# A change to a kernel

A Trainium2 kernel in raw Bass. Each change is traced through the code before it is run; then its result is given, and at the end why.

## The inputs

From the reference program:

~~~python
kernel_name = 'mk_decoder_postln_d1_seqx_r8_cb0b83'
~~~

The reference program's inputs, by name, type and shape:

~~~text
x: float32 [4, 256, 256]
ctx_1024: float32 [4, 256, 128]
L0_attn_Wq: float32 [2048, 256]
L0_attn_Wk: float32 [2048, 256]
L0_attn_Wv: float32 [2048, 256]
L0_attn_Wa: float32 [2048, 256]
L0_attn_ba: float32 [2048]
L0_attn_Wb: float32 [16, 256]
L0_attn_bb: float32 [16]
L0_attn_Wg: float32 [2048, 256]
L0_attn_Wo: float32 [256, 2048]
L0_attn_qc_w: float32 [2048, 1, 4]
L0_attn_qc_b: float32 [2048]
L0_attn_kc_w: float32 [2048, 1, 4]
L0_attn_kc_b: float32 [2048]
L0_attn_vc_w: float32 [2048, 1, 4]
L0_attn_vc_b: float32 [2048]
L0_attn_ln_g: float32 [128]
L0_attn_ln_b: float32 [128]
L0_xattn_in_proj_w: float32 [256, 128]
L0_xattn_conv_w: float32 [256, 1, 4]
L0_xattn_conv_b: float32 [256]
L0_xattn_x_proj_w: float32 [40, 256]
L0_xattn_dt_proj_w: float32 [256, 8]
L0_xattn_dt_proj_b: float32 [256]
L0_xattn_A_log: float32 [256, 16]
L0_xattn_D: float32 [256]
L0_ffn_w1: float32 [1024, 256]
L0_ffn_w2: float32 [1024, 256]
L0_ffn_w3: float32 [256, 1024]
~~~

## The kernel

This version passes the check below. Parts that the changes do not touch are left out, as marked.

~~~python
from contextlib import ExitStack
import numpy as np
import concourse.bass as bass
from concourse import mybir
ALU = mybir.AluOpType
ACT = mybir.ActivationFunctionType
F32 = mybir.dt.float32
BF16 = mybir.dt.bfloat16
AX = mybir.AxisListType.X
P = 128
B, S, HID = 4, 256, 256
T = B * S
H, D = 16, 128
SCALE = D ** -0.5
HG = 4
G = H // HG
NB = HG * B
KT = HID // P
TAPS = 4
EPS = 1e-5
N8 = S // 8
N = 16
BC = 2 * N
SPLIT = 6
NV = 3 * TAPS + 4
def flat(ap):
    return ap.rearrange("p s b -> p (s b)") if len(ap.shape) == 3 else ap.rearrange("p k s b -> p k (s b)")
def lowbit(n):
    return n & -n
RING = 6
def plan_attention():
    steps, grams, merges = [], [("block", 0)], []
    ahead, within = [], []
    for n in range(N8):
        mid = 8 * (n + 1)
        if mid < S:
            merges += [(mid, q) for q in range(lowbit(mid) // 8)]
    taken = done = 0
    for n in range(N8):
        mid = 8 * (n + 1)
        steps.append((mid - 4, 4, 0))
        if mid == S:
            break
        ng = lowbit(mid) // 8
        until = min(len(merges), done + RING)
        until = min(until, max(taken + 3, done + ng))
        ahead.append(list(range(taken, until)))
        taken = until
        grams += [("merge", j) for j in ahead[-1]] + [("block", n + 1)]
        within.append([])
        for q in range(ng):
            steps.append((mid, lowbit(mid), q))
            done += 1
            if taken < min(done + RING, len(merges)) and merges[taken][0] == mid:
                within[-1].append(taken)
                grams.append(("merge", taken))
                taken += 1
            else:
                within[-1].append(None)
    return steps, grams, merges, ahead, within
STEPS, GRAMS, MERGES, AHEAD, WITHIN = plan_attention()
STEP = {s: i for i, s in enumerate(STEPS)}
GRAM = {g: i for i, g in enumerate(GRAMS)}
MERGE = {a: j for j, a in enumerate(MERGES)}
def merge_step(j):
    mid, q = MERGES[j]
    return STEP[(mid, lowbit(mid), q)]
def gram_taker(g):
    return "vec" if g[0] == "block" else "act"
def taken_by(i):
    e = gram_taker(GRAMS[i])
    return e, sum(gram_taker(g) == e for g in GRAMS[:i + 1])
def masked_by_pool(j):
    return lowbit(MERGES[j][0]) <= 16
def pool_masks(j):
    return sum(masked_by_pool(i) for i in range(j + 1))
RESCALE = []
for _n in range(N8):
    if _n:
        RESCALE.append(8 * _n + 4)
    _mid = 8 * (_n + 1)
    if _mid < S and lowbit(_mid) != _mid:
        RESCALE.append(_mid)
Y_ORDER = [(half, b) for half in range(S // P) for b in range(B)]
RESCALED = {mid: i + 1 for i, mid in enumerate(RESCALE)}
def free(ap, offset, dims):
    return bass.AP(ap.tensor, ap.offset + offset, [ap.ap[0]] + dims)
def pairs(t, hl):
    return t[:, :, hl * B:hl * B + B].rearrange("p s b -> p b s")
def columns(block, m, q):
    return block.rearrange("p s b -> p (s b)")[:, q::m // 8]
def attention(nc, ctx, d, sb, sem, bank, c):
    xT = sb("xT", [P, KT, T])
    wall = sb("wall", [P, HG, 4, KT, D])
    wg = sb("wg", [P, HG, KT, D])
    wbT = sb("wbT", [P, KT, 3 * BC])
    vec = sb("vec", [P, HG, NV])
    bb = sb("bb", [P, 1])
    beta = sb("beta", [P, T], BF16)
    pick = sb("pick", [P, HG], BF16)
    wo = sb("wo", [P, HG, HID])
    lnv = sb("lnv", [P, 2])
    K = sb("K", [P, S, NB])
    KQ = sb("KQ", [P, 2, S, NB])
    W = sb("W", [P, S, NB])
    A = sb("A", [P, S, NB])
    RP = sb("RP", [P, 2, S, NB])
    V = sb("V", [P, NB * S + 64])
    V4 = sb("V4", [P, 8, NB])
    E = sb("E", [P, 2, 2, 4, 4 * NB])
    C5 = sb("C5", [P, 2, 2, 5 * NB])
    GH = sb("GH", [P, 2, 2, 4, 4, NB])
    pend = sb("pend", [P, 2, 2, 2, 4 * NB])
    tmp = sb("tmp", [P, 4, NB])
    prod = sb("prod", [P, 8, 4, NB])
    red = sb("red", [P, 2, 4 * NB])
    gm8 = sb("gm8", [P, 2, 2, 8 * NB])
    gmM = sb("gmM", [P, RING, 256])
    VT = sb("VT", [P, 2, P])
    tot = {m: sb(f"tot{m}", [P, S // m, NB]) for m in (4, 8, 16, 32, 64, 128)}
    tot[2] = RP[:, 0, 0:S // 2, :]
    yacc, cst = c.x1, c.cst
    Vr = V[:, 0:NB * S].rearrange("p (s b) -> p s b", b=NB)
    Kf, Of = (t.rearrange("p s b -> p (s b)") for t in (K[:, :, :], RP[:, 1]))
    RAW = B * (S + TAPS - 1)
    raw = [V[:, i * RAW:(i + 1) * RAW].rearrange("p (b s) -> p b s", b=B) for i in range(2)]
    sq = [RP[:, 0].rearrange("p s b -> p (s b)")[:, i * 512:(i + 1) * 512] for i in range(2)]
    sd = V
    b_rest = Kf[:, 0:T]
    b_part = Kf[:, T:T + T // 2].bitcast(BF16)
    BD, GM, TR, RR = bank[0:2], bank[2:4], bank[4:6], bank[6:8]
    PJ = [GM[0], GM[1], TR[0], TR[1]]
    bands = c.ps[:, 0:2 * 512].rearrange("p (x k u f) -> p x k u f", x=2, k=2, u=4)
    bandps = [t[:, :].rearrange("p (k u f) -> p k u f", k=2, u=4) for t in BD]
    s_in = sem("inputs_loaded")
    s_wts = sem("weights_loaded")
    s_late = sem("late_weights_loaded")
    s_arr = sem("engines_arrived")
    s_go = sem("next_group")
    names = ["proj_done", "proj_taken", "conv_done", "silu_done", "decay_ready", "beta_ready",
             "kq_ready", "w_ready", "pads_zero", "gram_done", "gram_vec", "gram_act", "gram_pool", "band_done",
             "gh_ready", "decays_ready", "v4_ready", "v_ready", "turn_done", "turned",
             "merge_done", "merged", "rescaled", "o_ready", "mean_done", "centred", "squared",
             "var_done", "ln_ready", "std_ready", "scaled", "affine_done", "norm_ready", "gate_done", "gate_ready", "y_done", "y_added",
             "dve_step", "pool_step", "affine_ready", "picked"]
    q = {n: sem(n) for n in names}
    s_x1 = sem("x1_step")
    s_x1s = sem("x1_std")
    s_const = sem("constants_set")
    s_bproj, s_braw, s_bsplit = sem("beta_projected"), sem("beta_raw"), sem("beta_split")
    c.s_x1, c.s_go = s_x1, s_go
    all_group_sems = [q[n] for n in names]
    NA = 2 * HG * 2
    def item_of(j):
        if j < NA:
            return j // 4, 3 + (j // 2) % 2, j % 2
        j -= NA
        return j // 6, 2 - (j // 2) % 3, j % 2
    NJ = 5 * HG * 2
    def sync_prog(sp):
        sp.dma_start(xT[:, :, :], d["xT"].rearrange("(k p) t -> p k t", p=P)).then_inc(s_in, 16)
        sp.dma_start(wbT[:, :, :], d["wbT"].rearrange("(k p) h -> p k h", p=P)).then_inc(s_in, 16)
        sp.dma_start(bb[0:3 * BC, :], d["bb"]).then_inc(s_in, 16)
        sp.dma_start(lnv[:, :], d["lnv"]).then_inc(s_in, 16)
        sp.dma_start(cst[:, :], d["cst"]).then_inc(s_in, 16)
        def load_projections(g):
            sp.dma_start(wall[:, :, :, :, :], d["wall"][g]).then_inc(s_wts, 16)
        def load_vectors(g):
            sp.dma_start(vec[:, :, :], d["vec"][g]).then_inc(s_wts, 16)
        def group(g, last):
            sp.dma_start(wg[:, :, :, :], d["wg"][g]).then_inc(s_late, 16)
            sp.dma_start(wo[:, :, :], d["wo"][g]).then_inc(s_late, 16)
            if not last:
                sp.wait_ge(q["proj_done"], NJ)
                load_projections(g + 1)
# ... lines 176 to 187 left out
        with sp.Fori(0, G - 1) as g:
            group(g, False)
        group(G - 1, True)
    def group_end(eng, g):
        eng.drain().then_inc(s_arr, 1)
        eng.wait_ge(s_go, g + 2)
    def pe_prog(pe):
# ... lines 195 to 198 left out
        for half in range(2):
            for kt in range(KT):
                mm = pe.matmul(BD[half][0:3 * BC, :], wbT[:, kt, :], xT[:, kt, 512 * half:512 * half + 512],
                               start=(kt == 0), stop=(kt == KT - 1))
            mm.then_inc(s_bproj, 1)
        pe.wait_ge(s_go, 1)
        with pe.Fori(0, G) as g:
            for j in range(NJ):
# ... lines 207 to 209 left out
                if mat < 4:
                    for kt in range(KT):
                        mm = pe.matmul(PJ[j % 4][:, :], wall[:, hl, mat, kt, :],
                                       xT[:, kt, 512 * half:512 * half + 512],
                                       start=(kt == 0), stop=(kt == KT - 1))
                else:
                    pe.wait_ge(s_bsplit, SPLIT)
                    pe.wait_ge(q["picked"], 1)
                    mm = pe.matmul(PJ[j % 4][:, :], pick[0:3 * BC, hl:hl + 1].broadcast_to([3 * BC, P]),
                                   beta[0:3 * BC, 512 * half:512 * half + 512], start=True, stop=True)
                mm.then_inc(q["proj_done"], 1)
            pe.wait_ge(q["proj_taken"], NJ)
            pe.wait_ge(q["kq_ready"], HG)
            pe.wait_ge(q["silu_done"], 3 * HG)
            def gram(i):
                kind, at = GRAMS[i]
                if i >= 2:
                    e, k = taken_by(i - 2)
                    pe.wait_ge(q["gram_" + e], k)
                mid, qi = (8 * at, 0) if kind == "block" else MERGES[at]
                m = 8 if kind == "block" else lowbit(mid)
                tau = mid if kind == "block" else mid - m
                kk = columns(K[:, tau:tau + m, :], m, qi)
                qq = KQ[:, :, mid:mid + m, qi::m // 8]
                out = GM[i % 2][:, 0:256].rearrange("p (k t b) -> p k t b", k=2, t=m)
                pe.matmul(out, kk, qq, start=True, stop=True).then_inc(q["gram_done"], 1)
            def band(n):
                pe.wait_ge(q["gram_vec"], n + 1)
                if n:
                    pe.wait_ge(q["gh_ready"], n)
                for x in range(2):
                    for u in range(4):
                        mm = pe.matmul(bandps[x][:, :, u, NB * u:],
                                       cst[:, SEL + 4 * x + u:SEL + 4 * x + u + 1].broadcast_to([P, P]),
                                       gm8[:, n % 2, :, NB * (4 * x + u):NB * (4 * x + 4)],
                                       start=(u == 0), stop=(u == 3), skip_group_check=True)
                mm.then_inc(q["band_done"], 1)
            def turn(s):
                mid, m, qi = STEPS[s]
                if m == 4:
                    pe.wait_ge(q["v4_ready"], mid // 8 + 1)
                    src = columns(V4[:, :, :], 8, 0)
                else:
                    if qi == 0:
                        pe.wait_ge(q["v_ready"], mid // 8)
                    src = columns(Vr[:, mid - m:mid, :], m, qi)
                if s >= 2:
                    pe.wait_ge(q["turned"], s - 1)
                pe.transpose(TR[s % 2][:, 0:P], src, ident).then_inc(q["turn_done"], 1)
            def merge(s):
                mid, m, qi = STEPS[s]
                pe.wait_ge(q["turned"], s + 1)
                if s >= 2:
                    pe.wait_ge(q["merged"], s - 1)
                if m == 4:
                    n = mid // 8
                    rhs = gm8[:, n % 2, :, 4 * NB:]
                    out = RR[s % 2][:, 0:8 * NB].rearrange("p (k f) -> p k f", k=2)
                else:
                    j = MERGE[(mid, qi)]
                    if masked_by_pool(j):
                        pe.wait_ge(q["gram_pool"], pool_masks(j))
                    else:
                        pe.wait_ge(q["gram_act"], j + 1)
                    rhs, out = gmM[:, j % RING, :], RR[s % 2][:, 0:256]
                pe.matmul(out, VT[:, s % 2, :], rhs, start=True, stop=True)\
                  .then_inc(q["merge_done"], 1)
            gram(0)
            band(0)
            for n in range(N8):
                if n + 1 < N8:
                    for j in AHEAD[n]:
                        gram(GRAM[("merge", j)])
                    gram(GRAM[("block", n + 1)])
                s = STEP[(8 * n + 4, 4, 0)]
                turn(s)
                merge(s)
                if n + 1 < N8:
                    band(n + 1)
                    mid = 8 * (n + 1)
                    ng = lowbit(mid) // 8
                    s0 = STEP[(mid, lowbit(mid), 0)]
                    turn(s0)
                    for i in range(ng):
                        if i + 1 < ng:
                            turn(s0 + i + 1)
                        merge(s0 + i)
                        if WITHIN[n][i] is not None:
                            gram(GRAM[("merge", WITHIN[n][i])])
            pe.wait_ge(s_late, 32)
            for j in range(2 * HG):
                if j >= 2:
                    pe.wait_ge(q["gate_ready"], j - 1)
                elif j == 0:
                    pe.wait_ge(q["turned"], len(STEPS))
                for kt in range(KT):
                    mm = pe.matmul(TR[j % 2][:, :], wg[:, j // 2, kt, :],
                                   xT[:, kt, 512 * (j % 2):512 * (j % 2) + 512],
                                   start=(kt == 0), stop=(kt == KT - 1))
                mm.then_inc(q["gate_done"], 1)
            pe.wait_ge(q["o_ready"], N8)
            def mean(i):
                if i >= 2:
                    pe.wait_ge(q["centred"], i - 1)
                pe.matmul(BD[i % 2][:, :], ones, Of[:, 512 * i:512 * i + 512],
                          start=True, stop=True).then_inc(q["mean_done"], 1)
            def var(i):
                pe.wait_ge(q["squared"], i + 1)
                if i >= 2:
                    pe.wait_ge(q["ln_ready"], i - 1)
                pe.matmul(GM[i % 2][:, :], ones, sq[i % 2],
                          start=True, stop=True).then_inc(q["var_done"], 1)
            mean(0)
            for i in range(8):
                if i < 7:
                    mean(i + 1)
                var(i)
            pe.wait_ge(q["merged"], len(STEPS))
            for i, (half, b_) in enumerate(Y_ORDER):
                pe.wait_ge(q["norm_ready"], 4 * half + 4)
                if i >= 2:
                    pe.wait_ge(q["y_added"], i - 1)
                for hl in range(HG):
                    mm = pe.matmul(RR[i % 2][:, 0:HID], RP[:, 1, P * half:P * half + P, hl * B + b_],
                                   wo[:, hl, :], start=(hl == 0), stop=(hl == HG - 1))
                mm.then_inc(q["y_done"], 1)
            group_end(pe, g)
    def act_prog(act):
        act.wait_ge(s_in, 16 * 5)
        act.wait_ge(s_const, 2)
        act.wait_ge(s_bproj, 2)
        b2 = c.ps[0:3 * BC, 0:2 * 512]
        act.activation(b_rest[0:3 * BC, :], b2, ACT.Sigmoid, bias=bb[0:3 * BC, :]).then_inc(s_braw, 1)
        act.activation(beta[0:3 * BC, :], b2, ACT.Sigmoid, bias=bb[0:3 * BC, :]).then_inc(s_braw, 1)
        act.wait_ge(s_go, 1)
        with act.Fori(0, G) as g:
            act.wait_ge(q["pads_zero"], 1)
            for j in range(NA):
                hl, mat, half = item_of(j)
                act.wait_ge(q["proj_done"], j + 1)
                dst = pairs(A[:, :, :] if mat == 3 else KQ[:, 0], hl)[:, 2 * half:2 * half + 2, :]
                ps = PJ[j % 4][:, :].rearrange("p (b s) -> p b s", b=2)
                if mat == 3:
                    act.activation(dst, ps, ACT.Sigmoid, bias=vec[:, hl, NV - 1:NV])\
                       .then_inc(q["proj_taken"], 1)
                else:
                    act.copy(dst, ps).then_inc(q["proj_taken"], 1)
            def silu(i):
                hl, mat = i // 3, 2 - i % 3
                act.wait_ge(q["conv_done"], i + 1)
                dst = conv_dst(hl, mat)
                act.activation(dst, dst, ACT.Silu, bias=vec[:, hl, 3 * TAPS + mat:3 * TAPS + mat + 1])\
                   .then_inc(q["silu_done"], 1)
            for j in range(NA, NJ):
                hl, mat, half = item_of(j)
                i = (j - NA) // 2
                act.wait_ge(q["proj_done"], j + 1)
                if i >= 2 and half == 0:
                    act.wait_ge(q["conv_done"], i - 1)
                ps = PJ[j % 4][:, :].rearrange("p (b s) -> p b s", b=2)
                act.copy(raw[i % 2][:, 2 * half:2 * half + 2, TAPS - 1:], ps)\
                   .then_inc(q["affine_ready"], 1)
                act.activation(conv_dst(hl, mat)[:, 2 * half:2 * half + 2, :], ps, ACT.Copy,
                               scale=vec[:, hl, TAPS * mat + 3:TAPS * mat + 4])\
                   .then_inc(q["proj_taken"], 1)
                if half == 1 and i >= 1:
                    silu(i - 1)
            silu(3 * HG - 1)
            def gram_out(j):
                m = lowbit(MERGES[j][0])
                nb = P // m
                i = GRAM[("merge", j)]
                act.wait_ge(q["gram_done"], i + 1)
                if j >= RING:
                    act.wait_ge(q["merge_done"], merge_step(j - RING) + 1)
                if masked_by_pool(j):
                    act.copy(gmM[:, j % RING, :], GM[i % 2][:, 0:256]).then_inc(q["gram_act"], 1)
                    return
                for b_ in range(nb):
                    src = GM[i % 2][:, 0:256].rearrange("p (f b) -> p f b", b=nb)[:, :, b_]
                    dst = gmM[:, j % RING, :].rearrange("p (f b) -> p f b", b=nb)[:, :, b_]
                    keep = SCALE if m == 128 else cst[:, KEEP[m] + b_:KEEP[m] + b_ + 1]
                    ins = act.activation(dst, src, ACT.Copy, scale=keep)
                ins.then_inc(q["gram_act"], 1)
            def grams_out(js):
                for j in js:
                    gram_out(j)
            def turn_out(s):
                act.wait_ge(q["turn_done"], s + 1)
                if s >= 2:
                    act.wait_ge(q["merge_done"], s - 1)
                act.copy(VT[:, s % 2, :], TR[s % 2][:, 0:P]).then_inc(q["turned"], 1)
            for n in range(N8):
# ... lines 403 to 420 left out
            for i in range(8 + 1):
                if i < 8:
                    act.wait_ge(q["centred"], i + 1)
                    if i >= 2:
                        act.wait_ge(q["var_done"], i - 1)
                    act.activation(sq[i % 2], Of[:, 512 * i:512 * i + 512], ACT.Square)\
                       .then_inc(q["squared"], 1)
                if i:
                    act.wait_ge(q["var_done"], i)
# ... lines 430 to 442 left out
    def conv_dst(hl, mat):
        return pairs([KQ[:, 1], K[:, :, :], W[:, :, :]][mat], hl)
    def dve_prog(dve):
        mask8 = cst[:, 128:384]
        cnt = [0]
        def step(ins):
            ins.then_inc(q["dve_step"], 1)
            cnt[0] += 1
        def done():
            dve.wait_ge(q["dve_step"], cnt[0])
# ... lines 453 to 461 left out
        with dve.Fori(0, G) as g:
            cnt[0] = 0
            for i in range(3 * HG):
                hl, mat = i // 3, 2 - i % 3
                dve.wait_ge(q["proj_taken"], NA + 2 * i + 2)
                dve.wait_ge(q["affine_ready"], 2 * i + 2)
                dst = conv_dst(hl, mat)
                for k in range(TAPS - 1):
                    ins = dve.scalar_tensor_tensor(out=dst, in0=raw[i % 2][:, :, k:k + S],
                                                   scalar=vec[:, hl, TAPS * mat + k:TAPS * mat + k + 1],
                                                   in1=dst, op0=ALU.mult, op1=ALU.add)
                    if k < TAPS - 2:
                        step(ins)
# ... lines 475 to 482 left out
            def mask_block(n):
                dve.wait_ge(q["gram_done"], GRAM[("block", n)] + 1)
                if n >= 2:
                    dve.wait_ge(q["merge_done"], STEP[(8 * (n - 2) + 4, 4, 0)] + 1)
                dve.tensor_tensor(gm8[:, n % 2].rearrange("p k f -> p (k f)"),
                                  GM[GRAM[("block", n)] % 2][:, 0:256], mask8, ALU.mult)\
                   .then_inc(q["gram_vec"], 1)
            def weigh_keys(n):
                dve.wait_ge(q["band_done"], n + 1)
                dve.wait_ge(q["decays_ready"], n + 1)
                step(dve.tensor_tensor(GH[:, 0].rearrange("p x u t b -> p x u (t b)")[:, :, 0:3, NB:],
                                       bands[:, :, 0, 0:3, NB:], E[:, n % 2, :, 0:3, 0:3 * NB], ALU.mult))
            def weigh_queries(n):
                dve.tensor_tensor(GH[:, 1].rearrange("p x u t b -> p x (u t b)"),
                                  bands[:, :, 1].rearrange("p x u f -> p x (u f)"),
                                  E[:, n % 2].rearrange("p x u f -> p x (u f)"), ALU.mult)\
                   .then_inc(q["gh_ready"], 1)
            def solve4(n, x):
                t = 8 * n + 4 * x
                r = n % 2
                if (n, x) != (0, 0):
                    c5 = free(C5[:, r, x, 0:1], 0, [[NB, 2], [1, 4 * NB]])
                    step(dve.tensor_tensor(pend[:, r, x], flat(RP[:, :, t:t + 4, :]), c5, ALU.mult))
                    done()
                    w4 = flat(W[:, t:t + 4, :])
                    step(dve.tensor_tensor(w4, w4, pend[:, r, x, 0], ALU.add))
                    done()
                else:
                    step(dve.memset(pend[:, r, x], 0.0))
                for u in range(3):
                    k = 3 - u
                    step(dve.tensor_tensor(tmp[:, 0:k, :], GH[:, 0, x, u, u + 1:4, :],
                                           W[:, t + u:t + u + 1, :].broadcast_to([P, k, NB]), ALU.mult))
                    done()
                    rest = flat(W[:, t + u + 1:t + 4, :])
                    step(dve.tensor_tensor(rest, rest, flat(tmp[:, 0:k, :]), ALU.add))
                    done()
            def to_end(dst, n, x):
                t = 8 * n + 4 * x
                return dve.tensor_tensor(dst, W[:, t:t + 4, :], E[:, n % 2, x, :, 3 * NB:], ALU.mult)
            def weigh_outputs(n):
                uu = free(W[:, 8 * n:8 * n + 1, :], 0, [[NB, 8], [0, 4], [1, NB]])
                step(dve.tensor_tensor(prod[:, :, :, :],
                                       GH[:, 1].rearrange("p x u t b -> p (x u) t b"), uu, ALU.mult))
            def sum_outputs():
                step(dve.tensor_reduce(red[:, :, :], prod[:, :, :, :].rearrange("p (x u) t b -> p x (t b) u", x=2),
                                       AX, ALU.add))
            def outputs(n):
                t = 8 * n
                dve.tensor_tensor(RP[:, 1, t:t + 8, :].rearrange("p (x t) b -> p x (t b)", x=2),
                                  red[:, :, :], pend[:, n % 2, :, 1], ALU.add).then_inc(q["o_ready"], 1)
            def take(s):
                mid, m, qi = STEPS[s]
                dve.wait_ge(q["merge_done"], s + 1)
                if m == 4:
                    dst = flat(RP[:, :, mid:mid + 4, :])
                    src = RR[s % 2][:, 0:8 * NB].rearrange("p (k f) -> p k f", k=2)
                else:
                    dst = RP[:, :, mid:mid + m, qi::m // 8]
                    src = RR[s % 2][:, 0:256].rearrange("p (k t b) -> p k t b", k=2, t=m)
                if mid in RESCALED:
                    dve.wait_ge(q["rescaled"], RESCALED[mid])
                    dve.tensor_tensor(dst, dst, src, ALU.add).then_inc(q["merged"], 1)
                else:
                    dve.tensor_copy(dst, src).then_inc(q["merged"], 1)
            mask_block(0)
            weigh_keys(0)
            done()
            for n in range(N8):
                if n:
                    dve.wait_ge(q["merged"], STEP[(8 * n, lowbit(8 * n), 0)] + lowbit(8 * n) // 8)
                solve4(n, 0)
                if n >= 1:
                    dve.wait_ge(q["merge_done"], STEP[(8 * n - 4, 4, 0)] + 1)
                to_end(V4[:, 0:4, :], n, 0).then_inc(q["v4_ready"], 1)
                if n + 1 < N8:
                    mask_block(n + 1)
                weigh_queries(n)
                if n:
                    outputs(n - 1)
                s = STEP[(8 * n + 4, 4, 0)]
                take(s)
                dve.wait_ge(q["merged"], s + 1)
                solve4(n, 1)
                mid = 8 * (n + 1)
                if mid < S:
                    step(to_end(Vr[:, mid - 4:mid, :], n, 1))
                    ins = dve.tensor_tensor(Vr[:, mid - 8:mid - 4, :], V4[:, 0:4, :],
                                            tot[4][:, 2 * n + 1:2 * n + 2, :].broadcast_to([P, 4, NB]),
                                            ALU.mult)
                    m = 8
                    while mid % (2 * m) == 0:
                        step(ins)
                        done()
                        reg = Vr[:, mid - 2 * m:mid - m, :]
                        ins = dve.tensor_tensor(reg, reg, tot[m][:, mid // m - 1:mid // m, :]
                                                .broadcast_to([P, m, NB]), ALU.mult)
                        m *= 2
                    ins.then_inc(q["v_ready"], 1)
                dve.wait_ge(q["gh_ready"], n + 1)
                weigh_outputs(n)
                if mid < S:
                    weigh_keys(n + 1)
                done()
                sum_outputs()
                if mid < S:
                    for i in range(lowbit(mid) // 8):
                        take(STEP[(mid, lowbit(mid), i)])
            done()
            outputs(N8 - 1)
            def centre(i):
                o = Of[:, 512 * i:512 * i + 512]
                dve.wait_ge(q["mean_done"], i + 1)
                dve.tensor_tensor(o, o, BD[i % 2][:, :], ALU.subtract).then_inc(q["centred"], 1)
            def scale(i):
                o = Of[:, 512 * i:512 * i + 512]
                dve.wait_ge(q["std_ready"], i + 1)
                dve.wait_ge(q["centred"], i + 1)
                dve.tensor_tensor(o, o, sd[:, 512 * i:512 * i + 512], ALU.mult).then_inc(q["scaled"], 1)
            def gate(i):
                o = Of[:, 512 * i:512 * i + 512]
                dve.wait_ge(q["affine_done"], i + 1)
                dve.wait_ge(q["gate_ready"], 8)
                dve.tensor_tensor(o, o, Kf[:, 512 * i:512 * i + 512], ALU.mult).then_inc(q["norm_ready"], 1)
            for i in range(8):
                centre(i)
# ... lines 609 to 614 left out
            for i, (half, b_) in enumerate(Y_ORDER):
                yt = yacc[:, 2 * b_ + half, :]
                dve.wait_ge(q["y_done"], i + 1)
                dve.tensor_tensor(yt, yt, RR[i % 2][:, 0:HID], ALU.add).then_inc(q["y_added"], 1)
            group_end(dve, g)
        layernorm(dve, c, s_x1, s_x1s, yacc)
    def pool_prog(pool):
        mask8, mask16 = cst[:, 128:384], cst[:, 384:640]
        cnt = [0]
        def step(ins):
            ins.then_inc(q["pool_step"], 1)
            cnt[0] += 1
            pool.wait_ge(q["pool_step"], cnt[0])
# ... lines 628 to 635 left out
        with pool.Fori(0, G) as g:
# ... lines 637 to 639 left out
            ins.then_inc(q["pads_zero"], 1)
            pool.tensor_copy(pick[0:3 * BC, :], cst[0:3 * BC, bass.ds(g * HG + PICK, HG)])\
                .then_inc(q["picked"], 1)
            pool.wait_ge(q["proj_taken"], NA)
# ... lines 644 to 647 left out
            for hl in range(HG):
                pool.wait_ge(q["silu_done"], 3 * hl + 1)
                w = pairs(W[:, :, :], hl)
                pool.tensor_tensor(w, w, pairs(KQ[:, 0], hl), ALU.mult).then_inc(q["w_ready"], 1)
            def decays(n):
                if n >= 2:
                    pool.wait_ge(q["v_ready"], n - 1)
                r = n % 2
                e, c5, a = E[:, r, 0, 0, 0:1], C5[:, r, 0, 0:1], A[:, 0, 0:1]
                t0 = 8 * n
                def pair(off, k):
                    return free(e, off * NB, [[256, 2], [64 + NB, k], [1, NB]])
                def dec(off, k):
                    return free(a, (t0 + off) * NB, [[4 * NB, 2], [NB, k], [1, NB]])
                step(pool.tensor_copy(pair(1, 3), dec(1, 3)))
                step(pool.tensor_tensor(pair(2, 2), pair(1, 2), dec(2, 2), ALU.mult))
                step(pool.tensor_tensor(pair(3, 1), pair(2, 1), dec(3, 1), ALU.mult))
                pool.tensor_tensor(free(c5, NB, [[5 * NB, 2], [NB, 4], [1, NB]]),
                                   free(e, 0, [[256, 2], [NB, 4], [1, NB]]),
                                   free(a, t0 * NB, [[4 * NB, 2], [0, 4], [1, NB]]), ALU.mult)\
                    .then_inc(q["decays_ready"], 1)
            def rescale(mid):
                m = lowbit(mid)
                par = mid - m
                pool.wait_ge(q["merged"], STEP[(par, lowbit(par), 0)] + max(1, lowbit(par) // 8))
                reg = RP[:, :, mid:mid + m, :]
                t = free(tot[m][:, par // m:par // m + 1, :], 0, [[0, 2], [0, m], [1, NB]])
                ins = pool.tensor_tensor(reg, reg, t, ALU.mult)
                ins.then_inc(q["rescaled"], 1)
            def mask_merges(js):
                for j in js:
                    if masked_by_pool(j):
                        pool.wait_ge(q["gram_act"], j + 1)
                        pool.tensor_tensor(gmM[:, j % RING, :], gmM[:, j % RING, :],
                                           mask8 if lowbit(MERGES[j][0]) == 8 else mask16, ALU.mult)\
                            .then_inc(q["gram_pool"], 1)
            decays(0)
            for n in range(N8):
                if n:
                    rescale(8 * n + 4)
                if n + 1 < N8:
                    decays(n + 1)
                mid = 8 * (n + 1)
                if mid in RESCALED and mid < S:
                    rescale(mid)
                if n + 1 < N8:
                    mask_merges(AHEAD[n])
            group_end(pool, g)
    s_pm = sem("pool_memsets")
    return sync_prog, pe_prog, act_prog, dve_prog, pool_prog, s_in, s_x1, s_x1s
def split_rows(dve, parts, rest, part, signal):
    n = 0
    def step(ins):
        nonlocal n
        ins.then_inc(signal, 1)
        n += 1
        dve.wait_ge(signal, n)
    mid, low = slice(BC, 2 * BC), slice(2 * BC, 3 * BC)
    dve.tensor_tensor(rest[mid, :], rest[mid, :], parts[mid, :], ALU.subtract).then_inc(signal, 1)
    n += 1
    step(dve.tensor_tensor(rest[low, :], rest[low, :], parts[low, :], ALU.subtract))
    dve.tensor_copy(parts[mid, :], rest[mid, :]).then_inc(signal, 1)
    n += 1
    step(dve.tensor_copy(part[low, :], rest[low, :]))
    step(dve.tensor_tensor(rest[low, :], rest[low, :], part[low, :], ALU.subtract))
    dve.tensor_copy(parts[low, :], rest[low, :]).then_inc(signal, 1)
def layernorm(dve, c, s_step, s_std, y):
    n = 0
    def step(ins):
        nonlocal n
        ins.then_inc(s_step, 1)
        n += 1
        dve.wait_ge(s_step, n)
# ... lines 721 to 733 left out
LN_STEPS = 2 * (T // P)
LN_ALL = LN_STEPS + 1 + T // P
DM = 128
R = 8
ET = HID // P
MV = TAPS + 3 + N
FF = 4 * HID
FT = FF // P
NT = T // P
MAGIC = 1.5 * 2.0 ** 23
LOG1P = [1.0 / (2 * k + 1) for k in range(1, 7)]
def mamba(nc, d, sb, sem, bank, c):
    ctxT = sb("ctxT", [P, T])
    winT = sb("winT", [P, HID])
    xpT = sb("xpT", [P, ET, R + 3 * BC])
    dtT = sb("dtT", [P, HID])
    mv = sb("mvec", [P, ET, MV])
# ... lines 751 to 753 left out
    parts = sb("m_parts", [P, T], BF16)
    pick = sb("m_pick", [P, BC], BF16)
    dt = sb("m_dt", [P, ET * T])
    e = sb("m_e", [P, ET * T])
# ... lines 758 to 765 left out
    rest = s2[:, 0:T]
    part = s[:, 0:T // 2].bitcast(BF16)
    hC = sb("m_hC", [P, 2, T])
    zs = sb("m_zs", [P, NT, HID])
# ... lines 770 to 774 left out
    NIN = 5
    def loads(sp):
        sp.dma_start(ctxT[:, :], d["ctxT"]).then_inc(q["m_in"], 16)
        sp.dma_start(winT[:, :], d["winT"]).then_inc(q["m_in"], 16)
        sp.dma_start(xpT[:, :, :], d["xpT"].rearrange("(k p) r -> p k r", p=P)).then_inc(q["m_in"], 16)
        sp.dma_start(dtT[0:R, :], d["dtT"]).then_inc(q["m_in"], 16)
        sp.dma_start(mv[:, :, :], d["mvec"]).then_inc(q["m_in"], 16)
# ... lines 782 to 790 left out
        for cols, rows, first in ((slice(R, R + 3 * BC), 3 * BC, 4), (slice(0, R), R, 6)):
# ... lines 792 to 824 left out
    def act_prog(act, weight_sums):
# ... lines 826 to 835 left out
        for et in range(ET):
            act.wait_ge(q["m_conv"], et + 1)
            act.activation(u[:, et], u[:, et], ACT.Silu, bias=mv[:, et, TAPS:TAPS + 1])\
               .then_inc(q["m_u_ready"], 1)
        act.copy(pick[0:3 * BC, :], c.cst[0:3 * BC, PICK:PICK + BC]).then_inc(q["m_bc_raw"], 1)
        act.wait_ge(q["m_xd_done"], 2)
        act.copy(rest[0:3 * BC, :], c.ps[0:3 * BC, 4 * 512:6 * 512]).then_inc(q["m_bc_raw"], 1)
        act.copy(parts[0:3 * BC, :], c.ps[0:3 * BC, 4 * 512:6 * 512]).then_inc(q["m_bc_raw"], 1)
        act.wait_ge(q["m_xd_done"], 4)
        for half in range(2):
# ... lines 846 to 870 left out
    def dve_prog(dve):
        cnt = [0]
        def step(ins):
            ins.then_inc(q["m_step"], 1)
            cnt[0] += 1
            dve.wait_ge(q["m_step"], cnt[0])
# ... lines 877 to 885 left out
        for et in range(ET):
            dve.wait_ge(q["m_u_ready"], et + 1)
            dve.tensor_scalar(y[:, et * T:(et + 1) * T], uf[:, et * T:(et + 1) * T],
                              mv[:, et, TAPS + 2:TAPS + 3], None, ALU.mult).then_inc(q["m_hC_free"], 1)
        dve.wait_ge(q["m_bc_raw"], 3)
        split_rows(dve, parts, rest, part, q["m_parts_ready"])
# ... lines 892 to 903 left out
        dve.scalar_tensor_tensor(out=dt[:, :], in0=e[:, :], scalar=2.0, in1=dt[:, :],
                                 op0=ALU.mult, op1=ALU.add).then_inc(q["m_dt_ready"], 1)
        dve.tensor_scalar(negA[:, :], negA[:, :], -1.0, None, ALU.mult).then_inc(q["m_dt_ready"], 1)
        dve.wait_ge(q["m_dt_ready"], 2)
        dve.tensor_tensor(du[:, :], dt[:, :], uf, ALU.mult).then_inc(q["m_du"], 1)
# ... lines 909 to 913 left out
        with dve.Fori(0, ET) as et:
            def inputs(n):
                k = n % 2
                dve.wait_ge(q["m_b_done"], et * N + (n + 1))
                dve.tensor_tensor(dBu[:, k], du[:, bass.ds(et * T, T)], c.ps[:, 2048 * k:2048 * k + T], ALU.mult)\
                   .then_inc(q["m_dBu"], 1)
            dve.wait_ge(q["m_dA_free"], et * N + 2)
            inputs(0)
            for n in range(N):
# ... lines 923 to 926 left out
                dve.tensor_tensor_scan(out=h[:, k], data0=dA[:, k].rearrange("p b s -> p (b s)"), data1=dBu[:, k],
                                       initial=0.0, op0=ALU.mult, op1=ALU.add).then_inc(q["m_dA_free"], 1)
                if n + 1 < N:
                    if n:
# ... lines 931 to 948 left out
    def pool_prog(pool):
        pool.memset(raw[:, :, :, 0:TAPS - 1], 0.0).then_inc(q["m_pads"], 1)
        pool.wait_ge(q["m_hC_free"], 2)
        with pool.Fori(0, ET) as et:
            for n in range(N):
                pool.wait_ge(q["m_hC"], et * N + (n + 3))
                pool.sem_inc(q["m_seen"], 1)
                ys = y[:, bass.ds(et * T, T)]
                pool.tensor_tensor(ys, ys, hC[:, n % 2], ALU.add).then_inc(q["m_acc"], 1)
                pool.wait_ge(q["m_acc"], et * N + (n + 1))
                pool.sem_inc(q["m_hC_free"], 1)
    return loads, pe_prog, act_prog, dve_prog, pool_prog
def ffn(nc, d, sb, sem, bank, c):
# ... lines 962 to 984 left out
    TP = bank[4][:, :].bitcast(BF16)
    def loads(sp):
        sp.dma_start(wf["w1"][:, :].rearrange("p (k f) -> p k f", k=KT),
                     d["w1T"].rearrange("(k p) f -> p k f", p=P)).then_inc(q["w"], 16)
        sp.dma_start(wf["w2"][:, :].rearrange("p (k f) -> p k f", k=KT),
                     d["w2T"].rearrange("(k p) f -> p k f", p=P)).then_inc(q["w"], 16)
        sp.dma_start(wf["w3"][:, :].rearrange("p (k f) -> p k f", k=FT),
                     d["w3T"].rearrange("(k p) f -> p k f", p=P)).then_inc(q["w"], 16)
    def w_act(act):
        act.wait_ge(q["w"], 48)
        for i, k in enumerate(("w1", "w2", "w3")):
            if i:
                act.wait_ge(q["wsum"], i)
            act.activation(junk, wf[k][:, :], ACT.Abs, accum_out=wsum[:, i:i + 1]).then_inc(q["wsum"], 1)
        act.copy(identb[:, :], c.cst[:, 0:P]).then_inc(q["const"], 1)
    def w_pe(pe):
        pe.wait_ge(q["wsum"], 3)
        pe.matmul(bank[0][:, 0:3], c.ones, wsum[:, :], start=True, stop=True).then_inc(q["wmean"], 1)
    def w_dve(dve):
        n = 0
        def step(ins):
            nonlocal n
            ins.then_inc(q["wstep"], 1)
            n += 1
            dve.wait_ge(q["wstep"], n)
# ... lines 1010 to 1012 left out
        for i, k in enumerate(("w1", "w2", "w3")):
            step(dve.tensor_scalar(wf[k][:, :], wf[k][:, :], wscale[:, i:i + 1], MAGIC, ALU.mult, ALU.add))
            step(dve.tensor_scalar(wf[k][:, :], wf[k][:, :], MAGIC + 1, MAGIC - 1, ALU.min, ALU.max))
            dve.tensor_scalar(wq[k][:, :], wf[k][:, :], MAGIC, None, ALU.subtract).then_inc(q["wq"], 1)
    def root(pool, dst, src, scale, eps, signal):
        pool.tensor_scalar(dst, src, scale, eps, ALU.mult, ALU.add).then_inc(q["pool"], 1)
    def pool_prog(pool):
        n = 0
        pool.memset(col[:, 0:1], -0.5).then_inc(q["const"], 1)
        pool.wait_ge(q["const"], 2)
        pool.wait_ge(q["ssq"], NT)
        pool.tensor_scalar(rr, ssq, 1.0 / HID, 1e-6, ALU.mult, ALU.add).then_inc(q["pool"], 1)
        pool.wait_ge(q["pool"], 1)
        pool.tensor_tensor(rr, rr, col[:, 0:1].broadcast_to([P, NT]), ALU.pow).then_inc(q["rms"], 1)
        with pool.Fori(0, NT) as tb:
# ... lines 1028 to 1033 left out
            pool.tensor_tensor(hr, hr, col[:, 0:1], ALU.pow).then_inc(q["hrms"], 1)
    def quantise(dve, dst, work, src, r, s_, step):
        step(dve.tensor_scalar(work, src, r, s_, ALU.mult, ALU.mult))
        step(dve.tensor_scalar(work, work, MAGIC, MAGIC + 127, ALU.add, ALU.min))
        return dve.tensor_scalar(dst, work, MAGIC - 128, MAGIC, ALU.max, ALU.subtract)
    def dve_prog(dve):
        n = 0
        def step(ins):
            nonlocal n
            ins.then_inc(q["step"], 1)
            n += 1
            dve.wait_ge(q["step"], n)
# ... lines 1046 to 1061 left out
        def front(tb):
            at = (lambda a: a[:, tb:tb + 1]) if isinstance(tb, int) else (lambda a: a[:, bass.ds(tb, 1)])
            k = [0]
            K_ = 7
            def hstep(ins):
                ins.then_inc(q["hstep"], 1)
                k[0] += 1
                dve.wait_ge(q["hstep"], tb * K_ + k[0])
# ... lines 1070 to 1083 left out
        def back(tb):
            at = (lambda a: a[:, tb:tb + 1]) if isinstance(tb, int) else (lambda a: a[:, bass.ds(tb, 1)])
            xt = x2[:, :, :].rearrange("p n h -> p (n h)")[:, bass.ds(tb * HID, HID)]
            dve.wait_ge(q["y"], tb + 1)
            dve.scalar_tensor_tensor(out=xt, in0=bank[5][:, 0:HID], scalar=at(d3), in1=xt,
                                     op0=ALU.mult, op1=ALU.add).then_inc(q["x3"], 1)
            dve.wait_ge(q["x3"], tb + 1)
            dve.sem_inc(q["y_free"], 1)
# ... lines 1092 to 1096 left out
    def act_prog(act):
# ... lines 1098 to 1103 left out
        for tb in range(NT):
            act.wait_ge(q["turn"], tb + 1)
            src = bank[6 + tb % 2][:, :].bitcast(BF16)[:, 0:KT * P].rearrange("p (k t) -> p k t", k=KT)
            act.copy(xqT[:, :, P * tb:P * tb + P], src).then_inc(q["xqT"], 1)
        def front(tb):
            act.wait_ge(q["h"], tb + 1)
            act.activation(s1[:, :], c.ps[:, 0:1024], ACT.Silu, scale=d1[:, bass.ds(tb, 1)])\
               .then_inc(q["silu"], 1)
            act.wait_ge(q["hb"], tb + 1)
            act.activation(hsq[:, :], hb[:, :], ACT.Square, accum_out=hss)\
               .then_inc(q["hssq"], 1)
            act.wait_ge(q["hturn"], tb + 1)
            act.copy(hqT[:, :], TP).then_inc(q["hqT"], 1)
# ... lines 1117 to 1131 left out
        def up(tb):
            pe.wait_ge(q["h_free"], tb + 1)
            for i, k in enumerate(("w1", "w2")):
                for half in range(2):
                    for kt in range(KT):
                        mm = pe.matmul(bank[2 * i + half][:, :],
                                       xqT[:, :, :].rearrange("p k t -> p (k t)")[:, bass.ds(tb * P + kt * T, P)],
                                       wq[k][:, kt * FF + 512 * half:kt * FF + 512 * half + 512],
                                       start=(kt == 0), stop=(kt == KT - 1))
            mm.then_inc(q["h"], 1)
        def down(tb):
            pe.wait_ge(q["hq"], tb + 1)
            for j in range(FT):
                mm = pe.transpose(TP[:, j * P:j * P + P], hq[:, j * P:j * P + P], identb[:, :])
            mm.then_inc(q["hturn"], 1)
            pe.wait_ge(q["hqT"], tb + 1)
            pe.wait_ge(q["y_free"], tb + 1)
            for j in range(FT):
                mm = pe.matmul(bank[5][:, 0:HID], hqT[:, j * P:j * P + P], wq["w3"][:, j * HID:j * HID + HID],
                               start=(j == 0), stop=(j == FT - 1))
            mm.then_inc(q["y"], 1)
# ... lines 1153 to 1158 left out
SEL = 640
KEEP = {32: SEL + 8, 64: SEL + 12}
PICK = SEL + 14
NCST = PICK + BC
class Shared:
    pass
def build(nc, d, out):
    with ExitStack() as ctx:
        def alloc(stack):
            return lambda name, shape, dt=F32: stack.enter_context(nc.sbuf_tensor(name, shape, dt))
        def sem(name):
            return ctx.enter_context(nc.semaphore(name))
        sb = alloc(ctx)
        c = Shared()
        c.ps = ctx.enter_context(nc.psum_tensor("psum", [P, 8 * 512], F32))
        bank = [c.ps[:, 512 * i:512 * i + 512] for i in range(8)]
# ... lines 1175 to 1193 left out
        def root(act, s_step, s_std):
            act.wait_ge(s_step, LN_STEPS)
            act.activation(c.rstd[:, :], c.mv[:, :, 1], ACT.Sqrt, bias=c.eps5).then_inc(s_std, 1)
        @block.sync
        def _(sp):
            sp.dma_start(c.x1[:, :, :], d["x"].rearrange("(n p) h -> p n h", p=P)).then_inc(c.s_tok, 16)
            a_sync(sp)
            m_load(sp)
            f_load(sp)
            sp.wait_ge(s_x3, LN_ALL)
            sp.dma_start(out.rearrange("b s h -> (b s) h").rearrange("(n p) h -> p n h", p=P),
                         c.x1[:, :, :]).then_inc(s_out, 16)
            sp.wait_ge(s_out, 16)
        @block.tensor
        def _(pe):
            a_pe(pe)
            m_pe(pe)
            pe.wait_ge(c.s_x2, 1)
            w_pe(pe)
            f_pe(pe)
        @block.scalar
        def _(act):
            a_act(act)
            root(act, s_x1, s_x1s)
            m_act(act, w_act)
            root(act, c.s_x2, s_x2s)
            f_act(act)
            root(act, s_x3, s_x3s)
        @block.vector
        def _(dve):
            a_dve(dve)
            m_dve(dve)
            layernorm(dve, c, c.s_x2, s_x2s, c.x1)
            w_dve(dve)
            f_dve(dve)
            layernorm(dve, c, s_x3, s_x3s, c.x1)
        @block.gpsimd
        def _(pool):
            a_pool(pool)
            m_pool(pool)
            f_pool(pool)
# ... lines 1235 to 1248 left out
def thrice(rows):
    out = np.zeros((3, BC) + rows.shape[1:], rows.dtype)
    out[:, :rows.shape[0]] = rows
    return out.reshape((3 * BC,) + rows.shape[1:])
def kernel(**inp):
# ... lines 1254 to 1288 left out
    d = {k[3:]: nc.dram_tensor(k, v.shape, _mybir.dt.from_np(v.dtype), kind="ExternalInput").ap()
         for k, v in arrays.items()}
    out = nc.dram_tensor("out", (B, S, HID), F32, kind="ExternalOutput").ap()
# ... lines 1292 to 1295 left out
~~~

## The check

Each version is built for the chip and then run in the instruction-level simulator with its race detector on. The run must end, and the outputs must be finite and agree with the reference within bounds. A version can fail by a data race, a semaphore race, a deadlock, NaN or inf, wrong values, a read of memory that it has not written, or a refusal by the build. The simulator fills memory that was never written with NaN and refuses most reads of bytes that still belong to an earlier tile. The race detector takes semaphore waits and drains, with what follows from them, as order. Queue order serves between TensorE's matmuls and transposes, except in the row-tile case below; on another engine it does not order a compute instruction's write after an earlier compute instruction's read, whatever the distance. It also counts as data races, when nothing orders them, two engines on one PSUM bank and 32-partition quadrant, reads included; two matmuls from different row tiles of one tiling mode into one bank and quadrant; and two Pool instructions in which different Q7 cores both read or both write the same 16 partitions, the cores being counted from each operand's start partition. A wait on an engine's compute instruction covers its earlier compute instructions. Most reads of SBUF or PSUM bytes last written under another tensor's name are refused, padding included.

## Change 1, to the kernel above

~~~diff
--- before.py
+++ after.py
@@ -27,7 +27,7 @@
     return ap.rearrange("p s b -> p (s b)") if len(ap.shape) == 3 else ap.rearrange("p k s b -> p k (s b)")
 def lowbit(n):
     return n & -n
-RING = 6
+RING = 8
 def plan_attention():
     steps, grams, merges = [], [("block", 0)], []
     ahead, within = [], []
@@ -65,6 +65,13 @@
 def merge_step(j):
     mid, q = MERGES[j]
     return STEP[(mid, lowbit(mid), q)]
+def in_halves(m):
+    return m in (8, 16)
+def first_place(s):
+    mid, m, q = STEPS[s]
+    return (s - q + 1) % 2, 256 + q * (8 * P // m)
+def firsts(s):
+    return sum(in_halves(m) for _, m, _ in STEPS[:s + 1])
 def gram_taker(g):
     return "vec" if g[0] == "block" else "act"
 def taken_by(i):
@@ -93,7 +100,6 @@
     xT = sb("xT", [P, KT, T])
     wall = sb("wall", [P, HG, 4, KT, D])
     wg = sb("wg", [P, HG, KT, D])
-    wbT = sb("wbT", [P, KT, 3 * BC])
     vec = sb("vec", [P, HG, NV])
     bb = sb("bb", [P, 1])
     beta = sb("beta", [P, T], BF16)
@@ -105,7 +111,7 @@
     W = sb("W", [P, S, NB])
     A = sb("A", [P, S, NB])
     RP = sb("RP", [P, 2, S, NB])
-    V = sb("V", [P, NB * S + 64])
+    V = sb("V", [P, NB * S])
     V4 = sb("V4", [P, 8, NB])
     E = sb("E", [P, 2, 2, 4, 4 * NB])
     C5 = sb("C5", [P, 2, 2, 5 * NB])
@@ -126,6 +132,7 @@
     raw = [V[:, i * RAW:(i + 1) * RAW].rearrange("p (b s) -> p b s", b=B) for i in range(2)]
     sq = [RP[:, 0].rearrange("p s b -> p (s b)")[:, i * 512:(i + 1) * 512] for i in range(2)]
     sd = V
+    wbT = W[:, :, :].rearrange("p s b -> p (s b)")[:, 0:KT * 3 * BC].rearrange("p (k r) -> p k r", k=KT)
     b_rest = Kf[:, 0:T]
     b_part = Kf[:, T:T + T // 2].bitcast(BF16)
     BD, GM, TR, RR = bank[0:2], bank[2:4], bank[4:6], bank[6:8]
@@ -140,7 +147,7 @@
     names = ["proj_done", "proj_taken", "conv_done", "silu_done", "decay_ready", "beta_ready",
              "kq_ready", "w_ready", "pads_zero", "gram_done", "gram_vec", "gram_act", "gram_pool", "band_done",
              "gh_ready", "decays_ready", "v4_ready", "v_ready", "turn_done", "turned",
-             "merge_done", "merged", "rescaled", "o_ready", "mean_done", "centred", "squared",
+             "merge_done", "merged", "first_done", "first_merged", "rescaled", "o_ready", "mean_done", "centred", "squared",
              "var_done", "ln_ready", "std_ready", "scaled", "affine_done", "norm_ready", "gate_done", "gate_ready", "y_done", "y_added",
              "dve_step", "pool_step", "affine_ready", "picked"]
     q = {n: sem(n) for n in names}
@@ -256,12 +263,14 @@
                 if s >= 2:
                     pe.wait_ge(q["turned"], s - 1)
                 pe.transpose(TR[s % 2][:, 0:P], src, ident).then_inc(q["turn_done"], 1)
-            def merge(s):
+            def merge(s, first=False):
                 mid, m, qi = STEPS[s]
                 pe.wait_ge(q["turned"], s + 1)
                 if s >= 2:
                     pe.wait_ge(q["merged"], s - 1)
                 if m == 4:
+                    if s and in_halves(STEPS[s - 1][1]):
+                        pe.wait_ge(q["first_merged"], firsts(s))
                     n = mid // 8
                     rhs = gm8[:, n % 2, :, 4 * NB:]
                     out = RR[s % 2][:, 0:8 * NB].rearrange("p (k f) -> p k f", k=2)
@@ -272,8 +281,20 @@
                     else:
                         pe.wait_ge(q["gram_act"], j + 1)
                     rhs, out = gmM[:, j % RING, :], RR[s % 2][:, 0:256]
+                    if in_halves(m):
+                        rhs = rhs.rearrange("p (k f) -> p k f", k=2)
+                        out = out.rearrange("p (k f) -> p k f", k=2)
+                        nf = 4 * P // m
+                        if first:
+                            x, at = first_place(s)
+                            rhs = rhs[:, :, 0:nf]
+                            out = RR[x][:, at:at + 2 * nf].rearrange("p (k f) -> p k f", k=2)
+                        else:
+                            rhs, out = rhs[:, :, nf:], out[:, :, nf:]
+                            if qi:
+                                pe.wait_ge(q["first_merged"], firsts(s))
                 pe.matmul(out, VT[:, s % 2, :], rhs, start=True, stop=True)\
-                  .then_inc(q["merge_done"], 1)
+                  .then_inc(q["first_done" if first else "merge_done"], 1)
             gram(0)
             band(0)
             for n in range(N8):
@@ -293,9 +314,16 @@
                     for i in range(ng):
                         if i + 1 < ng:
                             turn(s0 + i + 1)
+                        if in_halves(8 * ng):
+                            merge(s0 + i, first=True)
+                            continue
                         merge(s0 + i)
                         if WITHIN[n][i] is not None:
                             gram(GRAM[("merge", WITHIN[n][i])])
+                    if in_halves(8 * ng):
+                        assert WITHIN[n] == [None] * ng
+                        for i in range(ng):
+                            merge(s0 + i)
             pe.wait_ge(s_late, 32)
             for j in range(2 * HG):
                 if j >= 2:
@@ -531,30 +559,48 @@
                 t = 8 * n
                 dve.tensor_tensor(RP[:, 1, t:t + 8, :].rearrange("p (x t) b -> p x (t b)", x=2),
                                   red[:, :, :], pend[:, n % 2, :, 1], ALU.add).then_inc(q["o_ready"], 1)
-            def take(s):
+            def take(s, first=False):
                 mid, m, qi = STEPS[s]
-                dve.wait_ge(q["merge_done"], s + 1)
+                if first:
+                    dve.wait_ge(q["first_done"], firsts(s - qi + m // 8 - 1))
+                else:
+                    dve.wait_ge(q["merge_done"], s + 1)
                 if m == 4:
                     dst = flat(RP[:, :, mid:mid + 4, :])
                     src = RR[s % 2][:, 0:8 * NB].rearrange("p (k f) -> p k f", k=2)
                 else:
                     dst = RP[:, :, mid:mid + m, qi::m // 8]
                     src = RR[s % 2][:, 0:256].rearrange("p (k t b) -> p k t b", k=2, t=m)
+                    if first:
+                        x, at = first_place(s)
+                        dst = dst[:, :, 0:4]
+                        src = RR[x][:, at:at + 8 * P // m].rearrange("p (k t b) -> p k t b", k=2, t=4)
+                    elif in_halves(m):
+                        dst, src = dst[:, :, 4:], src[:, :, 4:]
+                signal = q["first_merged"] if first else q["merged"]
                 if mid in RESCALED:
                     dve.wait_ge(q["rescaled"], RESCALED[mid])
-                    dve.tensor_tensor(dst, dst, src, ALU.add).then_inc(q["merged"], 1)
+                    dve.tensor_tensor(dst, dst, src, ALU.add).then_inc(signal, 1)
                 else:
-                    dve.tensor_copy(dst, src).then_inc(q["merged"], 1)
+                    dve.tensor_copy(dst, src).then_inc(signal, 1)
             mask_block(0)
             weigh_keys(0)
             done()
             for n in range(N8):
                 if n:
-                    dve.wait_ge(q["merged"], STEP[(8 * n, lowbit(8 * n), 0)] + lowbit(8 * n) // 8)
+                    m = lowbit(8 * n)
+                    last = STEP[(8 * n, m, 0)] + m // 8 - 1
+                    if in_halves(m):
+                        dve.wait_ge(q["first_merged"], firsts(last))
+                    else:
+                        dve.wait_ge(q["merged"], last + 1)
                 solve4(n, 0)
                 if n >= 1:
                     dve.wait_ge(q["merge_done"], STEP[(8 * n - 4, 4, 0)] + 1)
                 to_end(V4[:, 0:4, :], n, 0).then_inc(q["v4_ready"], 1)
+                if n and in_halves(lowbit(8 * n)):
+                    for i in range(lowbit(8 * n) // 8):
+                        take(STEP[(8 * n, lowbit(8 * n), 0)] + i)
                 if n + 1 < N8:
                     mask_block(n + 1)
                 weigh_queries(n)
@@ -587,7 +633,7 @@
                 sum_outputs()
                 if mid < S:
                     for i in range(lowbit(mid) // 8):
-                        take(STEP[(mid, lowbit(mid), i)])
+                        take(STEP[(mid, lowbit(mid), i)], first=in_halves(lowbit(mid)))
             done()
             outputs(N8 - 1)
             def centre(i):
@@ -683,10 +729,10 @@
                             .then_inc(q["gram_pool"], 1)
             decays(0)
             for n in range(N8):
+                if n + 1 < N8:
+                    decays(n + 1)
                 if n:
                     rescale(8 * n + 4)
-                if n + 1 < N8:
-                    decays(n + 1)
                 mid = 8 * (n + 1)
                 if mid in RESCALED and mid < S:
                     rescale(mid)
~~~

### Trace

**Step 1. The diff in order.**
- `RING` 6 to 8: `plan_attention`, `gmM` slots, ring waits.
- New helpers `in_halves`, `first_place`, `firsts`: pure arithmetic on `STEPS`.
- `wbT` loses its tensor and becomes a view of the first 192 floats of `W`. `V` loses 64 floats.
- Semaphores `first_done` and `first_merged` are added to `names`.
- PE `merge` gains a `first` form. For m = 8 or 16 it writes output times 0..3 to `RR[x]`, columns 256 up; the plain form writes times 4 up.
- The PE loop issues all firsts of such a mid, then all seconds.
- DVE `take` splits alike: firsts at the end of trip n, seconds in trip n+1 after `to_end`. The wait before `solve4(n, 0)` changes.
- Pool: `decays(n + 1)` moves before `rescale(8 * n + 4)`.

**Step 2. Plan and assert.** At n=0, `until = min(8, max(3, 1)) = 3`, so `AHEAD[0] = [0, 1, 2]`. `MERGES[3]` is (24, 0), not mid 8, so the within entry is None. In general `until` is at least `done + ng` when ng ≤ 8, so every merge of an m = 8 or 16 mid is taken ahead. The `assert` holds. Only mid 128 (ng = 16) exceeds the ring.

**Step 3. Ring reuse.** ACT's `gram_out(j)` waits for `merge_done` of merge j-8. `merge_done` now counts seconds, which PE issues after the firsts, and matmuls complete in program order, so both reads of `gmM[j % 8]` are over. An ahead gram has j < done + 8, so merge j-8 is issued in an earlier trip. In mid 128, merge i precedes the gram that reuses its slot. The ACT trip itself (lines 403 to 420) is unseen.

**Step 4. `wbT` in `W`.** Who overwrites these bytes? ACT's `conv_dst` for mat 2 does so first. ACT has passed `act.wait_ge(s_bproj, 2)`, which follows the last matmul reading `wbT`. DVE and Pool touch `W` later, behind `proj_taken` and `silu_done`. The DMA writes under the name `W` and is not repeated per group. Printed uses of `V` end at 4096 floats (`raw` ends at 2072), so the pad has no visible user.

**Step 5. Space in bytes.** `xT`, `wall`, `wg` take 28672. `vec`, `bb`, `beta`, `pick`, `wo`, `lnv` take 6420. `K`, `KQ`, `W`, `A`, `RP` take 114688, and `V` 16384. `V4`, `E`, `C5`, `GH`, `pend`, `tmp`, `prod`, `red`, `gm8` take 16896. `gmM` takes 8192, `VT` 1024, the `tot` tensors 8064, `cst` 2744, and `x1` (8 × 256 floats) 8192. The sum is 211276, against 212992 for the 208 KiB that the Trainium skill's SBUF page gives as usable. That leaves about 1,500 bytes for hidden shared tensors such as `ones` (512 if [P, P]), `mv` and `rstd`. The net growth is 1024. It appears to fit, but the total cannot be completed.

**Step 6. Layout of halves.** For m = 16, `gmM` holds k × t × b with b = 8, so nf = 32 is four times. The first output is 64 columns at 256 + 64q; for m = 8 it is 128 columns at 256. `take` reads `8 * P // m` columns as k=2, t=4, matching. The seconds use `nf:` on both sides and `dst[:, :, 4:]`. Each matmul has start and stop, so clearing the bank's bits costs nothing. Everything stays below column 512.

**Step 7. Bank conflicts in RR.** Firsts of a mid starting at s0 use bank (s0+1)%2, the bank of 4-step s0-1. Is that still being read? `merge` waits only for `merged` ≥ s0-1, but `turn(s0)` waited for `v_ready`, incremented by DVE after `dve.wait_ge(q["merged"], s + 1)` for that 4-step. Its read is over.

Second q=0 goes to bank s0%2 while DVE reads firsts in the other bank. Step s0-2, that bank's previous user, is covered by `merged` ≥ s0-1. Second q=1 goes to the firsts' bank, and `if qi` waits for `first_merged`. The next 4-step waits for `first_merged` and `merged` ≥ s-1. With ng=1 it reuses the firsts' bank; with ng=2 it reuses bank s0%2, whose step s0 is then taken. DVE starts firsts only after all firsts of the mid. At n=0, s0=1: firsts in RR[0], second in RR[1], next 4-step s=2 in RR[0] after `first_merged` 1. No conflict remains.

**Step 8. Can the waits cycle?** Mid 16 has steps 3 and 4. PE issues firsts 3 and 4, then second 3 needing `merged` ≥ 2, and second 4 needing `merged` ≥ 3 and `first_merged` 3. DVE took step 2 before `v_ready`; it takes both firsts at the end of trip 1, then solves and takes seconds in trip 2 before `mask_block`. Each wait looks to earlier work. Pool's `rescale(20)` needs `merged` 5, met by those seconds; `rescale(24)` has the same wait, and DVE's first of 24 comes afterwards. The last trip, n=31, still takes the seconds of mid 248.

**Step 9. RP data order.** `solve4(n, 0)` reads rows 8n..8n+3, exactly the firsts' rows. `solve4(n, 1)` follows the 4-step, whose `rescaled` wait passes through Pool's wait on all seconds of 8n. The `merged` order stays that of `STEPS`: seconds of 8n, then 8n+4. `rescale(8n+4)` does not touch the rows being solved.

**Step 10. Waits lost at trip start.** `to_end(V4[:, 0:4, :])` overwrites bytes DVE read in trip n-1. The `first_merged` wait is on later DVE work, so it covers that read. It also covers the `sum_outputs` step. PE's reads of `Vr` for mid 8n ended before all its firsts completed, because each first waits on `turned`. `VT` slots are freed by `merge_done`, meaning seconds, so ACT cannot overwrite between halves.

**Step 11. Pool order.** Does `decays(n + 1)` overwrite `E` or `C5` too soon? It waits for `v_ready` ≥ n, incremented in trip n-1 after both solves, `weigh_queries(n-1)` and the last `to_end`. Later work in that trip uses slot n%2. Pool's own unstepped read in `decays(n-1)` is ordered through DVE's `decays_ready` wait. Static counts follow the new issue order.

**Step 12. Forecast.** No printed line leaves an access open. The riskiest new access is the first-half write into the previous 4-step's bank, closed by the `v_ready` wait in `turn`. The second q=1 write is closed by the `first_merged` wait. Residual risk is hidden space and the unseen ACT trip. The version is expected to pass.

Verdict before the run: it passes the check (chance of passing: 86 in 100).

### Result

The version passed the check.

## Why change 1 passed

A near version failed with a data race:

~~~text
PsumBankConflict: PSUM bank conflict (core 0): DVE READ(psum) and the earlier PE WRITE(psum) both use PSUM bank 7, partitions 0-31, and nothing orders them: the earlier instruction is PE instruction #102 and engine DVE is only synchronized with PE instructions through #101.
Prior Instruction I-379 :  PE Matmult wait:S[gram_pool]>=1 out=[dt.float32@psum_set+3648:[[4096, 128], [128, 2], [1, 64]]] in=[dt.float32@gmM_set+64:[[2048, 128], [128, 2], [1, 64]], dt.float32@VT_set+128:[[256, 128], [1, 128]]] start_tensor_calc=True stop_tensor_calc=True tile_size=(128, 128) tile_position=(0, 0)  update:S[merge_done]++1
[cut]
~~~

From that version to this one:

~~~diff
--- before.py
+++ after.py
@@ -68,4 +68,7 @@
 def in_halves(m):
     return m in (8, 16)
+def first_place(s):
+    mid, m, q = STEPS[s]
+    return (s - q + 1) % 2, 256 + q * (8 * P // m)
 def firsts(s):
     return sum(in_halves(m) for _, m, _ in STEPS[:s + 1])
@@ -267,4 +270,6 @@
                     pe.wait_ge(q["merged"], s - 1)
                 if m == 4:
+                    if s and in_halves(STEPS[s - 1][1]):
+                        pe.wait_ge(q["first_merged"], firsts(s))
                     n = mid // 8
                     rhs = gm8[:, n % 2, :, 4 * NB:]
@@ -280,6 +285,13 @@
                         rhs = rhs.rearrange("p (k f) -> p k f", k=2)
                         out = out.rearrange("p (k f) -> p k f", k=2)
-                        part = slice(0, 4 * P // m) if first else slice(4 * P // m, P)
-                        rhs, out = rhs[:, :, part], out[:, :, part]
+                        nf = 4 * P // m
+                        if first:
+                            x, at = first_place(s)
+                            rhs = rhs[:, :, 0:nf]
+                            out = RR[x][:, at:at + 2 * nf].rearrange("p (k f) -> p k f", k=2)
+                        else:
+                            rhs, out = rhs[:, :, nf:], out[:, :, nf:]
+                            if qi:
+                                pe.wait_ge(q["first_merged"], firsts(s))
                 pe.matmul(out, VT[:, s % 2, :], rhs, start=True, stop=True)\
                   .then_inc(q["first_done" if first else "merge_done"], 1)
@@ -550,5 +562,8 @@
             def take(s, first=False):
                 mid, m, qi = STEPS[s]
-                dve.wait_ge(q["first_done"] if first else q["merge_done"], firsts(s) if first else s + 1)
+                if first:
+                    dve.wait_ge(q["first_done"], firsts(s - qi + m // 8 - 1))
+                else:
+                    dve.wait_ge(q["merge_done"], s + 1)
                 if m == 4:
                     dst = flat(RP[:, :, mid:mid + 4, :])
@@ -557,7 +572,10 @@
                     dst = RP[:, :, mid:mid + m, qi::m // 8]
                     src = RR[s % 2][:, 0:256].rearrange("p (k t b) -> p k t b", k=2, t=m)
-                    if in_halves(m):
-                        part = slice(0, 4) if first else slice(4, m)
-                        dst, src = dst[:, :, part], src[:, :, part]
+                    if first:
+                        x, at = first_place(s)
+                        dst = dst[:, :, 0:4]
+                        src = RR[x][:, at:at + 8 * P // m].rearrange("p (k t b) -> p k t b", k=2, t=4)
+                    elif in_halves(m):
+                        dst, src = dst[:, :, 4:], src[:, :, 4:]
                 signal = q["first_merged"] if first else q["merged"]
                 if mid in RESCALED:
~~~

Each merge step with m of 8 or 16 is now done by two matmuls, and DVE takes the first result while PE may already issue the second. The checker's rule decides: two engines on one PSUM bank and quadrant need an order, whatever the columns. The Trainium skill's PSUM page gives the same rule for the chip.

The near version sent both halves to `RR[s % 2]`. Its message names the PE write at `psum_set+3648`, which is 7 × 512 + 64: bank 7, `RR[1]`, column 64, updating `merge_done` after `gram_pool` ≥ 1. That is the second half of step 1, where nf = 64. The unprinted DVE read is likely `take(1, first=True)`: `first_done` orders it through PE #101, and the second half is #102.

Here `return (s - q + 1) % 2, 256 + q * (8 * P // m)` puts the first of step 1 into `RR[0]`, and `take` reads it from there. With two firsts in that bank, `firsts(s - qi + m // 8 - 1)` makes DVE wait for both. The second of q = 1 returns to that bank, but only after `pe.wait_ge(q["first_merged"], firsts(s))`. The next 4-step has the same guard through `if s and in_halves(STEPS[s - 1][1])`.

The trace in hindsight. The forecast was right. Step 7 decided it: second q=0 goes to bank s0%2 while DVE reads the firsts in the other bank, the separation whose absence failed the near version. It also closes the q=1 second and the next 4-step with `first_merged`. Step 12 ranks the previous 4-step's bank as riskiest; the near run failed between the two halves, a pair step 7 had closed. Step 3 left the ACT trip open and step 5 the unseen shared tensors beyond 211276 bytes; the pass settles both for the build and the simulator.

To carry over. When one PSUM result is split so that an engine reads one part while TensorE writes the other, check the bank of each part, not the columns, and check the wait before each later matmul that returns to the bank being read.
